# A change to a kernel

A Trainium2 kernel in raw Bass. Each change is traced through the code before it is run; then its result is given, and at the end why.

## The inputs

From the reference program:

~~~python
kernel_name = 'mk_lm_tower_d1_tok_ids768_r4_bb73b2'
~~~

The reference program's inputs, by name, type and shape:

~~~text
x: int32 [64, 128]
L0_tok_emb: float32 [50257, 192]
L0_attn_W_qkv: float32 [192, 4608]
L0_attn_b_qkv: float32 [4608]
L0_attn_W_proj: float32 [1536, 192]
L0_attn_b_proj: float32 [192]
L0_ffn_switch_w: float32 [192, 8]
L0_ffn_switch_b: float32 [8]
L0_ffn_w1: float32 [8, 192, 768]
L0_ffn_b1: float32 [8, 768]
L0_ffn_w2: float32 [8, 768, 192]
L0_ffn_b2: float32 [8, 192]
~~~

## The kernel

This version passes the check below. Parts that the changes do not touch are left out, as marked.

~~~python
from contextlib import ExitStack
import concourse.bass as bass
from concourse import mybir
ALU = mybir.AluOpType
ACT = mybir.ActivationFunctionType
AX = mybir.AxisListType
F32 = mybir.dt.float32
F16 = mybir.dt.float16
BF16 = mybir.dt.bfloat16
I32 = mybir.dt.int32
U16 = mybir.dt.uint16
U8 = mybir.dt.uint8
P = 128
B, T = 64, 128
N = B * T
D = 192
HEADS = 8
HD = HEADS * D
DH = D // 2
GT = T // HEADS
G = N // GT
TG = G // P
CG = P // GT
UNIT = 2
CU = P // UNIT
CHUNKS = (G + 1 + CG - 1) // CG
E = 8
F = 768
FC = F // P
# ... lines 30 to 32 left out
MU = MS * CG
FILLS = 8
# ... lines 35 to 41 stand in the diff
BYTES = BIG + 2
PAY = BYTES + 2 * T
def build(nc, x, emb, w_qkv, b_qkv, w_proj, b_proj, sw, sb_, w1, b1, w2, b2, out):
    ctx = ExitStack()
    with ctx:
        def sb(name, shape, dt=F32):
            return ctx.enter_context(nc.sbuf_tensor(name, shape, dt))
# ... lines 49 to 56 stand in the diff
        AREA = 2 * 3 * HD
        area = sb("area", [P, AREA])
        wqkv_s = area[0:DH + 1, :].rearrange("p (h n) -> p h n", h=2)
# ... lines 60 to 62 left out
        w1_s = sb("w1_s", [DH + 1, 2, E, F])
        w2_s = sb("w2_s", [P, FC, E, D])
        b2_s = sb("b2_s", [E, D])
        WORK = 8192
        work = sb("work", [P, WORK])
        ident = sb("ident", [P, P])
        ident_h = sb("ident_h", [P, P], F16)
# ... lines 70 to 75 stand in the diff
        iota_rb = sb("iota_rb", [P, P], F16)
        iota_1h = sb("iota_1h", [P, P], F16)
        iota_f = sb("iota_f", [P, P])
# ... lines 79 to 127 left out
        mult = sb("mult", [P, 1])
        cur = sb("cur", [P, NCOL])
        cols = sb("cols", [P, CHUNKS + 1, NCOL])
        zl = sb("zl", [P, 1])
        zl_row = sb("zl_row", [GT, P])
        emb_t = sb("emb_t", [P, D])
# ... lines 134 to 147 stand in the diff
        zero0 = sb("zero0", [P, D + 2])
        bz = zero0[:, 0:D]
# ... lines 150 to 153 left out
        banks = [ctx.enter_context(nc.psum_tensor(f"bank{i}", [P, 512], F32)) for i in range(8)]
        mm = banks[0:4]
        ps_s = banks[4:6]
        ps_t = banks[6]
        ps_m = banks[7]
        ps_y = ps_m[:, 0:D]
        ps_x = ps_m[:, D:D + P]
# ... lines 161 to 166 stand in the diff
        ps_from = ps_s[1][:, 0:FROM]
        ps_zl = ps_m[:, 0:1]
        ps_zrow = ps_m[0:GT, 8:8 + P]
# ... lines 170 to 174 left out
        used = [0]
        def cut(base, n):
            a = used[0]
            used[0] += n
            assert used[0] <= base.shape[1]
            return base[:, a:a + n]
# ... lines 181 to 184 left out
        used[0] = 0
# ... lines 186 to 190 left out
        vp = cut(work, CG * D).rearrange("p (g v) -> p g v", g=CG)
        ex = cut(work, CG * P).rearrange("p (g l) -> p g l", g=CG)
        pt = at_k[:, 0:CG * P].rearrange("p (g l) -> p g l", g=CG)
# ... lines 194 to 202 stand in the diff
        tied = cut(area, P // 2).bitcast(F16)
# ... lines 204 to 210 stand in the diff
        kept = cut(area, GT)
        z_out = cut(area, GT)
        v_h = cut(area, 1).bitcast(F16)[:, 0:1]
        sc = cut(area, 24)
        si = cut(area, 4).bitcast(I32)
        acc3 = cut(area, 3)
        add3 = cut(area, 3)
        slot_i = cut(area, 1).bitcast(I32)
# ... lines 219 to 224 stand in the diff
        s_small_in = sem("s_small_in")
        s_w1_in = sem("s_w1_in")
        s_w2_in = sem("s_w2_in")
# ... lines 228 to 269 left out
        s_bx = sem("s_bx")
        s_bx_out = sem("s_bx_out")
        s_z0_mm = sem("s_z0_mm")
        s_bz = sem("s_bz")
        s_fill_out = sem("s_fill_out")
        s_cur = sem("s_cur")
# ... lines 276 to 282 stand in the diff
        s_acc3_mm = sem("s_acc3_mm")
# ... lines 284 to 290 stand in the diff
        s_cz_mm = sem("s_cz_mm")
        s_yo_mm = sem("s_yo_mm")
# ... lines 293 to 299 left out
        s_pool_steps = sem("s_pool_steps")
        block = ctx.enter_context(nc.Block())
# ... lines 302 to 311 stand in the diff
            sp.dma_start(x_i[B:2 * B, :], x).then_inc(s_x_in, 16)
            sp.dma_start(wqkv_s[0:DH, 0, :], w_qkv[0:DH, :]).then_inc(s_wqkv_in, 16)
            sp.dma_start(wqkv_s[0:DH, 1, :], w_qkv[DH:D, :]).then_inc(s_wqkv_in, 16)
# ... lines 315 to 321 stand in the diff
            sp.wait_ge(s_counts, 1)
            n = sp.value_load(counts_i[0:1, 0:1], min_val=1, max_val=CHUNKS)
# ... lines 324 to 345 stand in the diff
        @block.gpsimd
        def _(pool):
            def iota(out_, pattern, base, mult_):
                return pool.iota(out_, pattern, base=base, channel_multiplier=mult_, allow_small_or_imprecise_dtypes=True)
            iota(row_i[:, 0:1], [[0, 1]], 0, 1)
            pool.memset(c128[:, :], 128.0)
            pool.drain().then_inc(s_rows_set, 1)
            iota(ibase[0:B, :], [[1, B]], 1, 0)
            iota(ibase[B:2 * B, :], [[1, B]], 1 + B, 0)
            pool.drain()
# ... lines 356 to 358 left out
            pool.drain()
            pool.memset(reset_g[:, :, 0:1], 0.0)
            pool.affine_select(out=ident_h[:, :], in_=ident_h[:, :], compare_op=ALU.not_equal, fill=1.0, base=0,
                               pattern=[[-1, P]], channel_multiplier=1)
            pool.drain()
            for h in range(2):
                pool.affine_select(out=before_h[B * h:B * (h + 1), :].rearrange("p (h b) -> p h b", h=2),
                                   in_=ones_h[B * h:B * (h + 1), :].rearrange("p (h b) -> p h b", h=2),
                                   compare_op=ALU.is_gt, fill=0.0, base=-h, pattern=[[1, 2], [2, B]], channel_multiplier=-2)
                iota(gid_h[B * h:B * (h + 1), :], [[1, TG]], 1 + TG * h, 2 * TG)
            pool.drain()
            pool.drain().then_inc(s_order, 1)
# ... lines 371 to 373 left out
            iota(iota_ru[:, :], [[1, CU], [0, UNIT]], 1, 0)
            iota(iota_rb[:, :], [[CG, CG], [0, GT]], 1, 0)
# ... lines 376 to 381 stand in the diff
            pool.memset(zero0[:, :], 0.0)
            pool.memset(cz[:, :], 0.0)
            pool.drain()
            pool.memset(halfm[0:CU, :], -2.0)
            pool.memset(halfm[CU:P, :], -1.0)
            pool.drain()
# ... lines 388 to 392 left out
            pool.drain()
            pool.memset(xt[DH:DH + 1, 0, :], 1.0)
            pool.memset(xft[DH:DH + 1, 0, :], 1.0)
            pool.drain()
# ... lines 397 to 399 left out
            pool.affine_select(out=ident[:, :], in_=ident[:, :], compare_op=ALU.not_equal, fill=1.0, base=0,
                               pattern=[[-1, P]], channel_multiplier=1)
            pool.affine_select(out=lead_h[:, :].rearrange("p (h u) -> p h u", h=2), in_=lead_h[:, :].rearrange("p (h u) -> p h u", h=2),
                               compare_op=ALU.not_equal, fill=1.0, base=0, pattern=[[0, 2], [-UNIT, CU]], channel_multiplier=1)
            pool.drain().then_inc(s_consts, 1)
# ... lines 405 to 410 left out
            for k in range(1, MS):
# ... lines 412 to 414 left out
                pool.drain()
            pool.tensor_scalar(slot_of[:, 2:3], slot_of[:, 1:2], -float(CG), None, ALU.mult)
            pool.drain()
            pool.tensor_tensor(slot_of[:, 3:4], slot_of[:, 0:1], slot_of[:, 2:3], ALU.add)
            pool.drain()
            pool.tensor_scalar(units[:, :, :], unit_of[:, :, :], slot_of[:, 3:4], None, ALU.is_equal)
            pool.tensor_scalar(others[:, :, :], others[:, :, :], slot_of[:, 1:2], -1e30, ALU.is_equal, ALU.mult)
            pool.drain()
            pool.tensor_scalar(unit_of[:, :, :], units[:, :, :], -1.0, 1.0, ALU.mult, ALU.add)
            pool.drain()
            pool.tensor_tensor(others[:, :, :], others[:, :, :],
                               unit_of[:, :, :].rearrange("p (o j) k -> p o (j k)", o=1).to_broadcast([MU, MS, P]), ALU.mult)
            pool.drain().then_inc(s_mask, 1)
            def deviation(s, count):
                pool.wait_ge(s_var, count)
                pool.sem_inc(s_pool_steps, 1)
                pool.tensor_scalar(s[:, 9:10], s[:, 7:8], EPS, None, ALU.add)
                pool.drain()
# ... lines 433 to 435 left out
            with pool.Fori(0, n) as c:
                pool.wait_ge(s_id, c + 1)
                pool.sem_inc(s_pool_steps, 1)
# ... lines 439 to 445 stand in the diff
                pool.sem_inc(s_pool_steps, 1)
                pool.wait_ge(s_fill_out, 16 * FILLS)
                pool.indirect_dma_start(out_halves, bass.IndirectOffsetOnAxis(ap=slot_i[:, 0:1], axis=0), yo, None,
# ... lines 449 to 457 left out
            pool.sem_inc(s_pool_steps, 1)
# ... lines 459 to 461 left out
        def _(se):
            se.dma_start(bproj_s[:, :], b_proj.rearrange("(o n) -> o n", o=1)).then_inc(s_small_in, 16)
            se.dma_start(wsw_s[0:DH, :, :], sw.rearrange("(h p) e -> p h e", h=2)).then_inc(s_small_in, 16)
            se.dma_start(wsw_s[DH:DH + 1, 0, :], sb_.rearrange("(o n) -> o n", o=1)).then_inc(s_small_in, 16)
            se.dma_start(wproj_s[:, :, :], w_proj.rearrange("(j p) d -> p j d", p=DH)).then_inc(s_wproj_in, 16)
            se.dma_start(w1_s[0:DH, 0, :, :], w1[:, 0:DH, :].rearrange("e p f -> p e f")).then_inc(s_w1_in, 16)
            x_bytes = x_i.bitcast(U8).rearrange("p (t k) -> p t k", k=4)
            se.wait_ge(s_x_in, 32)
            for t in range(TG):
                se.activation(pay[:, t, BYTES:BYTES + T], x_bytes[:, :, 1], ACT.Copy, scale=256.0)
                last = se.copy(pay[:, t, BYTES + T:PAY], x_bytes[:, :, 0])
# ... lines 473 to 475 left out
            with se.Fori(0, n) as c:
# ... lines 477 to 482 left out
                se.wait_ge(s_act_tiles, c * 9 + 12)
                se.dma_start(v_d, vn).then_inc(s_v_stored, 16)
                for i in range(4):
                    k = 3 + 2 * i
                    se.wait_ge(s_tile_mm, c * 15 + k + 1)
                    se.copy(qt[:, i % 2, :, 4 * (i // 2):4 * (i // 2) + 4, :].rearrange("p g j r -> p j g r"),
                            mm[k % 4][0:DH, :].rearrange("p (j g r) -> p j g r", j=4, g=CG)).then_inc(s_act_tiles, 1)
                se.wait_ge(s_v_stored, c * 16 + 16)
# ... lines 491 to 493 left out
                for half in range(2):
                    se.wait_ge(s_max, c * 2 + half + 1)
                    for g in range(4 * half, 4 * half + 4):
                        last = se.activation(ex[:, g, :], ps_s[half][:, P * (g % 4):P * (g % 4 + 1)], ACT.Exp, bias=sm[:, 1, g:g + 1])
                    last.then_inc(s_exp, 1)
                for half in range(2):
                    se.wait_ge(s_pt_mm, c * 2 + half + 1)
                    se.copy(pt[:, 4 * half:4 * half + 4, :].rearrange("p g a -> p (g a)"), ps_t[:, :]).then_inc(s_pt, 1)
                for i in range(2):
                    k = 11 + 2 * i
                    se.wait_ge(s_tile_mm, c * 15 + k + 1)
                    se.copy(ot[:, 0, :, 64 * i:64 * i + 64].rearrange("p j (g r) -> p g j r", r=GT),
# ... lines 506 to 516 stand in the diff
                    se.copy(yo[:, 4 * i * D:(4 * i + 2) * D], mm[2 * i][:, 0:2 * D]).then_inc(s_yo_act, 1)
            se.wait_ge(s_az, n)
            se.copy(zt[:, 10:GT, :], az[:, :].rearrange("p (r d) -> p r d", r=1).to_broadcast([P, GT - 10, D])).then_inc(s_zt_act, 1)
            se.nop()
        @block.tensor
        def _(pe):
# ... lines 523 to 531 left out
            for t in range(TG):
                last = pe.matmul(ps_s[0][:, 0:3], ones_h[:, :], cls[:, :, t], start=t == 0, stop=t == TG - 1)
            last.then_inc(s_rank_mm, 1)
# ... lines 535 to 537 left out
            def run_idle(k):
                for i in range(k):
                    pe.matmul(mm[3][:, :], ones_h[:, :], pay[:, :, :].rearrange("p t k -> p (t k)")[:, 0:512], start=True, stop=True)
# ... lines 541 to 544 left out
            def bank_left(c, k):
                prev = LEFT[k]
                base = 0 if k < 4 else 1
# ... lines 548 to 555 left out
            with pe.Fori(0, n) as c:
                pe.wait_ge(s_pick, c + 1)
                for t in range(TG):
                    pe.matmul(ps_from, pick[:, t, :], pay[:, t, 0:FROM], start=t == 0, stop=t == TG - 1)
                    last = pe.matmul(ps_row, pick[:, t, :], pay[:, t, FROM:PAY], start=t == 0, stop=t == TG - 1)
# ... lines 561 to 564 left out
                for t in range(TG):
                    last = pe.matmul(ps_zrow, gid_h[:, t:t + 1].to_broadcast([P, GT]), pick_z[:, t, :], start=t == 0, stop=t == TG - 1)
# ... lines 567 to 579 left out
                for i in range(8):
# ... lines 581 to 583 left out
                    for j in range(4):
                        a = which * HD + (4 * jb + j) * D + half * DH
                        o_ = mm[k % 4][0:DH, P * j:P * (j + 1)]
                        pe.matmul(o_, wqkv_s[:, 0, a:a + DH], xt[:, 0, :], start=True, stop=False)
                        last = pe.matmul(o_, wqkv_s[0:DH, 1, a:a + DH], xt[0:DH, 1, :], start=False, stop=True)
# ... lines 589 to 594 left out
                for half in range(2):
                    pe.matmul(ps_s[half][:, :], sides[:, half, :], others[:, :, :].rearrange("p s n -> p (s n)"), start=True, stop=False,
                              skip_group_check=True)
                    for g in range(4 * half, 4 * half + 4):
                        o_ = ps_s[half][:, P * (g % 4):P * (g % 4 + 1)]
                        for h in range(2):
                            last = pe.matmul(o_, qt[:, h, g, :, :].rearrange("p j r -> p (j r)"),
# ... lines 602 to 604 left out
                for half in range(2):
                    pe.wait_ge(s_p, c * 2 + half + 1)
                    pe.wait_ge(s_pt, c * 2 + half + 1)
                    for g in range(4 * half, 4 * half + 4):
                        last = pe.transpose(ps_t[:, P * (g % 4):P * (g % 4 + 1)], ex[:, g, :], ident[:, :])
                    last.then_inc(s_pt_mm, 1)
                pe.wait_ge(s_v_moved, c * 128 + 256)
                for i in range(4):
# ... lines 613 to 616 left out
                    for g in range(4 * gq, 4 * gq + 4):
                        last = pe.matmul(mm[k % 4][0:DH, P * (g % 4):P * (g % 4 + 1)],
                                         vp[:, g, half * DH:(half + 1) * DH], pt[:, g, :], start=True, stop=True)
                    last.then_inc(s_tile_mm, 1)
# ... lines 621 to 625 left out
                for j in range(HEADS):
                    for half in range(2):
                        last = pe.matmul(ps_y, ot[:, half, j, :], wproj_s[:, 2 * j + half, :],
                                         start=False, stop=j == HEADS - 1 and half == 1)
                last.then_inc(s_y_mm, 1)
                run_idle(11)
                pe.wait_ge(s_xf, c + 1)
                turn_rows(xf, ps_x, ps_x2).then_inc(s_xft_mm, 1)
# ... lines 634 to 660 stand in the diff
                    r = 2 * i + a
                    last = pe.matmul(mm[i][:, D * a:D * (a + 1)], lhs[:, 2 * r:2 * r + 2, :].rearrange("p h u -> p (h u)"), rhs,
# ... lines 663 to 700 stand in the diff
                for i in range(4):
                    rows_out(i, sel_k, acc, True).then_inc(s_yo_mm, 1)
            pe.nop()
        @block.vector
        def _(dve):
            def then(ins):
                dve.drain()
# ... lines 708 to 794 left out
            with dve.Fori(0, n) as c:
# ... lines 796 to 837 left out
                for i in range(4):
                    k = 4 + 2 * i
                    dve.wait_ge(s_tile_mm, c * 15 + k + 1)
                    dve.tensor_copy(kt[:, i % 2, :, 4 * (i // 2):4 * (i // 2) + 4, :].rearrange("p g j r -> p j g r"),
                                    mm[k % 4][0:DH, :].rearrange("p (j g r) -> p j g r", j=4, g=CG)).then_inc(s_dve_tiles, 1)
                dve.wait_ge(s_mrow_mm, c + 1)
                dve.tensor_copy(mrow[:, :], ps_t[:, 0:P]).then_inc(s_mrow, 1)
# ... lines 845 to 859 left out
                for i in range(2):
                    k = 12 + 2 * i
                    dve.wait_ge(s_tile_mm, c * 15 + k + 1)
                    dve.tensor_copy(ot[:, 1, :, 64 * i:64 * i + 64].rearrange("p j (g r) -> p g j r", r=GT),
# ... lines 864 to 870 stand in the diff
                dve.wait_ge(s_l_mm, c + 1)
                then(dve.tensor_reduce(rt[:, 0:1], ps_l, AX.X, ALU.max))
                dve.tensor_scalar(rt[:, 1:2], rt[:, 0:1], -1.0, None, ALU.mult)
                dve.tensor_scalar(rt[:, 24:32], ps_l, rt[:, 0:1], float(E), ALU.is_lt, ALU.mult).then_inc(s_lmax, 1)
# ... lines 875 to 885 stand in the diff
                dve.sem_inc(s_bz, 1)
            dve.memset(acc3, 0.0)
# ... lines 888 to 911 stand in the diff
                    then(dve.tensor_scalar(tmp_a, gb, src[:, 2:3], None, ALU.is_gt))
                    then(dve.scalar_tensor_tensor(out=tmp_a, in0=pb, scalar=src[:, 0:1], in1=tmp_a, op0=ALU.is_equal, op1=ALU.mult))
                    then(dve.scalar_tensor_tensor(out=tmp_a, in0=pb, scalar=src[:, 0:1], in1=tmp_a, op0=ALU.is_lt, op1=ALU.add))
# ... lines 915 to 918 left out
                dve.scalar_tensor_tensor(out=tied, in0=rb, scalar=route, in1=tmp_a, op0=ALU.is_equal, op1=ALU.mult).then_inc(s_ahead, 1)
# ... lines 920 to 924 left out
                dve.tensor_scalar(sc[:, 4:5], p0, prob, many, ALU.is_lt, ALU.mult)
                dve.tensor_tensor(tie_p, tie_p, same, ALU.mult)
                then(dve.scalar_tensor_tensor(out=more, in0=more, scalar=float(GT), in1=over_p, op0=ALU.mult, op1=ALU.add))
# ... lines 928 to 938 stand in the diff
                then(dve.tensor_scalar(room, room, -1.0, float(CAP), ALU.mult, ALU.add))
                then(dve.scalar_tensor_tensor(out=paired(kept), in0=halves(ps_t[:, 0:GT]), scalar=room, in1=halves(zrow), op0=ALU.is_lt, op1=ALU.mult))
# ... lines 941 to 943 left out
                lead_ps = ps_t[:, GT + 1:GT + 2]
                dve.wait_ge(s_moved, (n + j) * 16)
# ... lines 946 to 959 stand in the diff
                dve.tensor_scalar(left, tot3[:, 0:1], -1.0, float(CAP), ALU.mult, ALU.add)
                then(dve.tensor_tensor(both, tot3[:, 1:2], mz[:, :], ALU.add))
                then(dve.tensor_scalar(left, left, 0.0, both, ALU.max, ALU.min))
                then(dve.tensor_tensor(si[:, 0:1], left, tot3[:, 2:3], ALU.subtract))
# ... lines 964 to 970 stand in the diff
                                              accum_out=sc[0:GT, 18:19]))
                dve.tensor_scalar(sc[:, 15:16], sc[:, 13:14], -NOWHERE, NOWHERE, ALU.mult, ALU.add)
                dve.tensor_scalar(sc[0:GT, 16:17], pcol[0:GT, :], part[0:GT, :], None, ALU.is_lt)
                then(dve.tensor_scalar(sc[0:GT, 19:20], sc[0:GT, 18:19], float(GT), pcol[0:GT, :], ALU.mult, ALU.add))
                dve.scalar_tensor_tensor(out=zslot_i, in0=sc[:, 13:14], scalar=sc[:, 14:15], in1=sc[:, 15:16], op0=ALU.mult, op1=ALU.add)
# ... lines 976 to 985 stand in the diff
                dve.drain().then_inc(s_az, 1)
                for i in range(2):
                    dve.wait_ge(s_yo_mm, j * 4 + 2 * i + 2)
                    dve.tensor_copy(yo[:, (4 * i + 2) * D:(4 * i + 4) * D], mm[2 * i + 1][:, 0:2 * D]).then_inc(s_yo_dve, 1)
                then(dve.tensor_copy(cur[:, :], cols[:, bass.ds(j + 1, 1), :].rearrange("p o k -> p (o k)")))
                dve.sem_inc(s_cur, 1)
            dve.tensor_copy(zt[:, 0:10, :], az[:, :].rearrange("p (r d) -> p r d", r=1).to_broadcast([P, 10, D])).then_inc(s_zt_dve, 1)
# ... lines 993 to 1009 left out
~~~

## The check

Each version is built for the chip and then run in the instruction-level simulator with its race detector on. The run must end, and the outputs must be finite and agree with the reference within bounds. A version can fail by a data race, a semaphore race, a deadlock, NaN or inf, wrong values, a read of memory that it has not written, or a refusal by the build. The simulator fills memory that was never written with NaN and refuses most reads of bytes that still belong to an earlier tile.

## Change 1, to the kernel above

~~~diff
--- before.py
+++ after.py
@@ -35,7 +35,10 @@
 EPS = 1e-5
 NOWHERE = 65536.0
 PAD = 65535
-NCOL = 24
+NCOL = 28
+TILE = 32
+SLOTS = 12 * TILE
+SPARE = 3
 GID, RANKZ, KIND = GT, GT + 1, GT + 2
 FROM = GT + 4
 BIG = FROM + GT
@@ -49,8 +52,7 @@
         def sem(name):
             return ctx.enter_context(nc.semaphore(name))
         v_d = nc.dram_tensor("v_d", (P, HD), F32, kind="Internal").ap()
-        bx_d = nc.dram_tensor("bx_d", (CHUNKS * P, 2 * D), F32, kind="Internal").ap()
-        xft_d = nc.dram_tensor("xft_d", (CHUNKS * DH, 2 * P), F32, kind="Internal").ap()
+        bx_d = nc.dram_tensor("bx_d", (CHUNKS * P, 2 * D + 1), F32, kind="Internal").ap()
         out_rows = out.rearrange("b t d -> (b t) d")
         out_halves = out.rearrange("b (g r) d -> (b g) (r d)", r=HALF)
         out_groups = out.rearrange("b (g r) d -> (b g) (r d)", r=GT)
@@ -70,6 +72,9 @@
         ones = sb("ones", [P, P])
         ones_h = sb("ones_h", [P, P], F16)
         before_h = sb("before_h", [P, P], F16)
+        lower_h = sb("lower_h", [P, P], F16)
+        iota_s = sb("iota_s", [P, SLOTS], F16)
+        pcol3 = sb("pcol3", [P, 3])
         first = sb("first", [P, P])
         lead_h = sb("lead_h", [P, P], F16)
         iota_ru = sb("iota_ru", [P, P], F16)
@@ -134,14 +139,20 @@
         h_cur = sb("h_cur", [P, D])
         h1 = sb("h1", [P, D])
         xn = sb("xn", [P, D])
-        bx = sb("bx", [P, 2 * D + 2])
+        bx = sb("bx", [P, 2 * D + 3])
         xf = bx[:, 0:D]
-        bm = bx[:, D:2 * D]
+        bm = bx[:, D + 1:2 * D + 1]
+        bx_p = bx[:, 2 * D + 1:2 * D + 2]
+        bx_r = bx[:, 2 * D + 2:2 * D + 3]
         xt = sb("xt", [DH + 1, 2, P])
         xft = sb("xft", [DH + 1, 2, P])
         st = sb("st", [P, 12])
         st2 = sb("st2", [P, 12])
         rt = sb("rt", [P, 40])
+        onehot = sb("onehot", [P, E], F16)
+        spill = sb("spill", [P, 4, E])
+        place_s = sb("place_s", [P, 6])
+        extra_i = sb("extra_i", [1, SPARE], I32)
         sm = sb("sm", [P, 4, CG])
         mrow = sb("mrow", [P, P])
         mdiag = sb("mdiag", [P, P])
@@ -161,6 +172,10 @@
         ps_x2 = ps_m[:, D + P:D + 2 * P]
         ps_l = ps_m[:, D + 2 * P:D + 2 * P + E]
         ps_z0 = ps_m[:, 0:D + 2]
+        ps_cum = ps_t[:, 0:E]
+        ps_cnt = ps_t[:, E:2 * E]
+        ps_o = ps_m[:, 0:D]
+        ps_acc = ps_s[0][:, 0:D]
         ps_rank = ps_m[:, 0:3 * TG]
         ps_tot = ps_m[:, 32:35]
         ps_row = ps_t[:, 0:PAY - FROM]
@@ -194,9 +209,14 @@
         ot = at_q[0:DH, :].rearrange("p (h j t) -> p h j t", h=2, j=HEADS)
         used[0] = 0
         hg = cut(area, 2 * F).rearrange("p (a f) -> p a f", a=2)
+        ht = cut(area, F).rearrange("p (f s) -> p f s", f=FC)
+        xs = cut(area, 2 * SLOTS)[0:DH + 1, :].rearrange("p (h s) -> p h s", h=2)
+        perm = cut(area, SLOTS)
+        back = cut(area, 3 * P).rearrange("p (g t) -> p g t", g=3)
+        o_sb = cut(area, 3 * D).rearrange("p (g d) -> p g d", g=3)
+        xp = cut(area, D)
         acc = cut(area, D)
         yo = cut(area, HALF * D)
-        zt = cut(area, GT * D).rearrange("p (r d) -> p r d", r=GT)
         sel_b = cut(area, GT * CU).rearrange("p (s u) -> p s u", s=GT)
         sel_k = cut(area, GT * CU).rearrange("p (s u) -> p s u", s=GT)
         ahead = cut(area, P // 2).bitcast(F16)
@@ -204,7 +224,6 @@
         tmp_a = cut(area, P)
         tmp_b = cut(area, P)
         src = cut(area, 8)
-        w8 = cut(area, E)
         turned_e = cut(area, P)[0:E, :]
         zexc = cut(area, GT // 2).bitcast(F16)
         zinc = cut(area, GT)
@@ -219,6 +238,10 @@
         zslot_i = cut(area, 1).bitcast(I32)
         bslot_i = cut(area, 1).bitcast(I32)
         zsel = cut(area, P)[0:GT, :]
+        used[0] = 0
+        w1_x = cut(work, SPARE * 2 * F)[0:DH + 1, :].rearrange("p (t h f) -> p t h f", t=SPARE, h=2)
+        w2_x = cut(work, SPARE * FC * D).rearrange("p (t f d) -> p t f d", t=SPARE, f=FC)
+        zt = work[:, 0:GT * D].rearrange("p (r d) -> p r d", r=GT)
         s_x_in = sem("s_x_in")
         s_wqkv_in = sem("s_wqkv_in")
         s_wproj_in = sem("s_wproj_in")
@@ -276,7 +299,23 @@
         s_cur_in = sem("s_cur_in")
         s_turn_mm = sem("s_turn_mm")
         s_onehot = sem("s_onehot")
-        s_b2_mm = sem("s_b2_mm")
+        s_route = sem("s_route")
+        s_cnt_mm = sem("s_cnt_mm")
+        s_perm = sem("s_perm")
+        s_extra = sem("s_extra")
+        s_xs_mm = sem("s_xs_mm")
+        s_xs_act = sem("s_xs_act")
+        s_xs_dve = sem("s_xs_dve")
+        s_back = sem("s_back")
+        s_w1_x = sem("s_w1_x")
+        s_w2_x = sem("s_w2_x")
+        s_ht_mm = sem("s_ht_mm")
+        s_ht_act = sem("s_ht_act")
+        s_ht_dve = sem("s_ht_dve")
+        s_o_act = sem("s_o_act")
+        s_o_dve = sem("s_o_dve")
+        s_acc_mm = sem("s_acc_mm")
+        s_act_steps = sem("s_act_steps")
         s_ahead = sem("s_ahead")
         s_ahead_mm = sem("s_ahead_mm")
         s_acc3 = sem("s_acc3")
@@ -284,7 +323,6 @@
         s_h_mm = sem("s_h_mm")
         s_hg = sem("s_hg")
         s_o_mm = sem("s_o_mm")
-        s_o_read = sem("s_o_read")
         s_sel_b = sem("s_sel_b")
         s_sel_k = sem("s_sel_k")
         s_c = sem("s_c")
@@ -302,10 +340,9 @@
         @block.sync
         def _(sp):
             sp.sem_inc(s_v_moved, 128)
-            sp.sem_inc(s_bx_out, 32)
+            sp.sem_inc(s_bx_out, 16)
             sp.sem_inc(s_pt, 1)
-            sp.sem_inc(s_cur_in, 32)
-            sp.sem_inc(s_o_read, 2)
+            sp.sem_inc(s_cur_in, 16)
             sp.sem_inc(s_yo_act, 2)
             sp.sem_inc(s_yo_dve, 2)
             sp.dma_start(x_i[0:B, :], x).then_inc(s_x_in, 16)
@@ -315,7 +352,8 @@
             sp.dma_start(wqkv_s[DH:DH + 1, 0, :], b_qkv.rearrange("(o n) -> o n", o=1)).then_inc(s_wqkv_in, 16)
             sp.wait_ge(s_moved, 16)
             sp.dma_start(w1_s[0:DH, 1, :, :], w1[:, DH:D, :].rearrange("e p f -> p e f")).then_inc(s_w1_in, 16)
-            sp.dma_start(w1_s[DH:DH + 1, 0, :, :], b1.rearrange("(o e) f -> o e f", o=1)).then_inc(s_w1_in, 16)
+            for h in range(2):
+                sp.dma_start(w1_s[DH:DH + 1, h, :, :], b1.rearrange("(o e) f -> o e f", o=1)).then_inc(s_w1_in, 16)
             sp.dma_start(b2_s[:, :], b2).then_inc(s_w2_in, 16)
             for f in range(FC):
                 sp.dma_start(w2_s[:, f, :, :], w2.rearrange("e (c p) d -> c p e d", p=P)[f]).then_inc(s_w2_in, 16)
@@ -324,22 +362,20 @@
             with sp.Fori(0, n) as c:
                 sp.wait_ge(s_bx, c + 1)
                 sp.sem_inc(s_sp_steps, 1)
-                sp.dma_start(bx_d[bass.ds(c * P, P), :], bx[:, 0:2 * D]).then_inc(s_bx_out, 16)
-                sp.dma_start(xft_d[bass.ds(c * DH, DH), :], xft[0:DH, :, :].rearrange("p h t -> p (h t)")).then_inc(s_bx_out, 16)
+                sp.dma_start(bx_d[bass.ds(c * P, P), :], bx[:, 0:2 * D + 1]).then_inc(s_bx_out, 16)
             sp.wait_ge(s_bz, n)
             sp.sem_inc(s_sp_steps, 1)
             for i in range(FILLS):
                 rows = N // FILLS
                 sp.dma_start(out_rows[i * rows:(i + 1) * rows, :].rearrange("(p r) d -> p r d", p=P),
                              bz.rearrange("p (r d) -> p r d", r=1).to_broadcast([P, rows // P, D])).then_inc(s_fill_out, 16)
-            sp.wait_ge(s_bx_out, n * 32 + 32)
+            sp.wait_ge(s_bx_out, n * 16 + 16)
             sp.sem_inc(s_sp_steps, 1)
             with sp.Fori(0, n) as j:
                 sp.wait_ge(s_yo_mm, j * 4 + 4)
                 sp.sem_inc(s_sp_steps, 1)
-                sp.dma_start(bx[:, 0:2 * D], bx_d[bass.ds(j * P, P), :]).then_inc(s_cur_in, 16)
-                sp.dma_start(xft[0:DH, :, :].rearrange("p h t -> p (h t)"), xft_d[bass.ds(j * DH, DH), :]).then_inc(s_cur_in, 16)
-            sp.wait_ge(s_cur_in, n * 32 + 32)
+                sp.dma_start(bx[:, 0:2 * D + 1], bx_d[bass.ds(j * P, P), :]).then_inc(s_cur_in, 16)
+            sp.wait_ge(s_cur_in, n * 16 + 16)
             sp.sem_inc(s_sp_steps, 1)
             sp.wait_ge(s_fill_out, 16 * FILLS)
             sp.nop()
@@ -376,6 +412,11 @@
             iota(iota_1h[:, :], [[1, P]], 1, 0)
             iota(iota_c[:, :, :], [[0, 2], [1, T]], 1, 0)
             iota(iota_f[:, :], [[1, P]], 0, 0)
+            iota(iota_s[:, :], [[1, SLOTS]], 0, 0)
+            iota(pcol3[:, :], [[P, 3]], 0, 1)
+            pool.memset(bx[:, D:D + 1], 1.0)
+            pool.affine_select(out=lower_h[:, :], in_=ones_h[:, :], compare_op=ALU.is_gt, fill=0.0, base=0,
+                               pattern=[[1, P]], channel_multiplier=-1)
             iota(pcol[:, :], [[0, 1]], 0, 1)
             pool.memset(m16[:, :], 0.0)
             pool.memset(flags[:, :], 0.0)
@@ -439,7 +480,14 @@
                 pool.indirect_dma_start(emb_t[:, :], None, emb, bass.IndirectOffsetOnAxis(ap=idi[:, 0:1], axis=0)).then_inc(s_moved, 16)
                 deviation(st, c * 2 + 1)
                 deviation(st2, c * 2 + 2)
+            pool.wait_ge(s_w2_in, 16 * (FC + 1))
             with pool.Fori(0, n) as j:
+                pool.wait_ge(s_extra, j + 1)
+                pool.sem_inc(s_pool_steps, 1)
+                for t in range(SPARE):
+                    e = pool.value_load(extra_i[0:1, t:t + 1], min_val=0, max_val=E - 1)
+                    last = pool.tensor_copy(w2_x[:, t, :, :], w2_s[:, :, bass.ds(e, 1), :].rearrange("p f e d -> p f (e d)"))
+                last.then_inc(s_w2_x, 1)
                 pool.wait_ge(s_yo_act, j * 2 + 4)
                 pool.sem_inc(s_pool_steps, 1)
                 pool.wait_ge(s_yo_dve, j * 2 + 4)
@@ -506,11 +554,37 @@
                             mm[k % 4][0:DH, :].rearrange("p (g j r) -> p g j r", g=4, j=HEADS)).then_inc(s_act_tiles, 1)
                 se.wait_ge(s_lmax, c + 1)
                 se.activation(rt[:, 8:16], ps_l, ACT.Exp, bias=rt[:, 1:2], accum_out=rt[:, 2:3]).then_inc(s_lexp, 1)
+            def spare_first(t):
+                e = se.value_load(extra_i[0:1, t:t + 1], min_val=0, max_val=E - 1)
+                return se.copy(w1_x[:, t, :, :], w1_s[:, :, bass.ds(e, 1), :].rearrange("p h e f -> p h (e f)"))
+            def gelu(j, g):
+                for i in range(2):
+                    se.wait_ge(s_h_mm, j * 6 + 2 * g + i + 1)
+                    se.activation(hg[:, g % 2, 384 * i:384 * (i + 1)], mm[2 * (g % 2) + i][:, 0:384], ACT.Gelu).then_inc(s_hg, 1)
+            def hidden_turned(j, g, parts):
+                for i in range(parts):
+                    se.wait_ge(s_ht_mm, j * 6 + 2 * g + i + 1)
+                    se.copy(ht[:, 3 * i:3 * i + 3, :].rearrange("p f s -> p (f s)"), ps_s[i][:, 0:384]).then_inc(s_ht_act, 1)
+            def out_stored(j, g):
+                se.wait_ge(s_o_mm, j * 3 + g + 1)
+                se.copy(o_sb[:, g, :], ps_o).then_inc(s_o_act, 1)
+            se.wait_ge(s_w1_in, 64)
             with se.Fori(0, n) as j:
-                for e in range(E):
-                    for i in range(2):
-                        se.wait_ge(s_h_mm, j * 16 + 2 * e + i + 1)
-                        se.activation(hg[:, e % 2, 384 * i:384 * (i + 1)], mm[2 * (e % 2) + i][:, 0:384], ACT.Gelu).then_inc(s_hg, 1)
+                se.wait_ge(s_xs_mm, j + 1)
+                se.copy(xs[0:DH, 0, :], ps_s[0][0:DH, 0:SLOTS]).then_inc(s_xs_act, 1)
+                se.wait_ge(s_extra, j + 1)
+                se.sem_inc(s_act_steps, 1)
+                for t in range(SPARE - 1):
+                    spare_first(t)
+                gelu(j, 0)
+                spare_first(SPARE - 1).then_inc(s_w1_x, 1)
+                hidden_turned(j, 0, 2)
+                gelu(j, 1)
+                gelu(j, 2)
+                out_stored(j, 0)
+                hidden_turned(j, 1, 2)
+                out_stored(j, 1)
+                hidden_turned(j, 2, 1)
                 se.wait_ge(s_moved, (n + j) * 16)
                 for i in range(2):
                     se.wait_ge(s_yo_mm, j * 4 + 2 * i + 1)
@@ -634,27 +708,43 @@
                 pe.wait_ge(s_xft, c + 1)
                 pe.matmul(ps_l, xft[:, 0, :], wsw_s[:, 0, :], start=True, stop=False)
                 pe.matmul(ps_l, xft[0:DH, 1, :], wsw_s[0:DH, 1, :], start=False, stop=True).then_inc(s_l_mm, 1)
+                run_idle(5)
+                pe.wait_ge(s_route, c + 1)
+                pe.matmul(ps_cum, lower_h[:, :], onehot[:, :], start=True, stop=True)
+                pe.matmul(ps_cnt, ones_h[:, :], onehot[:, :], start=True, stop=True).then_inc(s_cnt_mm, 1)
+                pe.wait_ge(s_bx, c + 1)
+                pe.matmul(ps_z0, first[:, :], bx[:, D + 1:2 * D + 3], start=True, stop=True).then_inc(s_z0_mm, 1)
                 run_idle(8)
-                pe.wait_ge(s_bx, c + 1)
-                pe.matmul(ps_z0, first[:, :], bx[:, D:2 * D + 2], start=True, stop=True).then_inc(s_z0_mm, 1)
-            pe.wait_ge(s_w1_in, 48)
+            pe.wait_ge(s_w1_in, 64)
             pe.wait_ge(s_w2_in, 16 * (FC + 1))
-            def hidden(j, e):
+            def first_of(g, t, h, i):
+                k_ = DH + h
+                fs = slice(384 * i, 384 * (i + 1))
+                return w1_s[0:k_, h, 4 * g + t, fs] if g < 2 else w1_x[0:k_, t, h, fs]
+            def second_of(g, t, f):
+                return w2_s[:, f, 4 * g + t, :] if g < 2 else w2_x[:, t, f, :]
+            def tiles(g):
+                return 4 if g < 2 else SPARE
+            def hidden(g):
                 for i in range(2):
-                    if e > 1:
-                        pe.wait_ge(s_hg, j * 16 + 2 * (e - 2) + i + 1)
-                    bank = mm[2 * (e % 2) + i]
+                    bank = mm[2 * (g % 2) + i]
+                    for h in range(2):
+                        for t in range(tiles(g)):
+                            a = P * g + TILE * t
+                            last = pe.matmul(bank[TILE * t:TILE * (t + 1), 0:384], xs[0:DH + h, h, a:a + TILE], first_of(g, t, h, i),
+                                             start=h == 0, stop=h == 1)
+                    last.then_inc(s_h_mm, 1)
+            def turn_hidden(j, g):
+                for i in range(2):
+                    pe.wait_ge(s_hg, j * 6 + 2 * g + i + 1)
                     for f in range(3):
-                        fs = slice(P * (3 * i + f), P * (3 * i + f + 1))
-                        o_ = bank[:, P * f:P * (f + 1)]
-                        pe.matmul(o_, w1_s[:, 0, e, fs], xft[:, 0, :], start=True, stop=False)
-                        last = pe.matmul(o_, w1_s[0:DH, 1, e, fs], xft[0:DH, 1, :], start=False, stop=True)
-                    last.then_inc(s_h_mm, 1)
-            def expert_out(j, e):
-                pe.wait_ge(s_hg, j * 16 + 2 * e + 2)
-                pe.wait_ge(s_o_read, j * 8 + e + 1)
+                        last = pe.transpose(ps_s[i][:, P * f:P * (f + 1)], hg[:, g % 2, P * (3 * i + f):P * (3 * i + f + 1)], ident[:, :])
+                    last.then_inc(s_ht_mm, 1)
+            def expert_out(g):
                 for f in range(FC):
-                    last = pe.matmul(ps_s[e % 2][:, 0:D], hg[:, e % 2, P * f:P * (f + 1)], w2_s[:, f, e, :], start=f == 0, stop=f == FC - 1)
+                    for t in range(tiles(g)):
+                        last = pe.matmul(ps_o[TILE * t:TILE * (t + 1), :], ht[:, f, TILE * t:TILE * (t + 1)], second_of(g, t, f),
+                                         start=f == 0, stop=f == FC - 1)
                 last.then_inc(s_o_mm, 1)
             def rows_out(i, lhs, rhs, opened):
                 for a in range(2):
@@ -663,38 +753,51 @@
                                      start=not opened and a == 0, stop=opened, skip_group_check=True)
                 return last
             with pe.Fori(0, n) as j:
-                pe.wait_ge(s_cur_in, j * 32 + 32)
+                pe.wait_ge(s_cur_in, j * 16 + 16)
                 pe.wait_ge(s_yo_act, j * 2 + 2)
                 pe.wait_ge(s_yo_dve, j * 2 + 2)
-                hidden(j, 0)
+                pe.wait_ge(s_perm, j + 1)
+                pe.matmul(ps_s[0][0:DH, 0:SLOTS], bx[:, 0:DH], perm, start=True, stop=True)
+                pe.matmul(ps_s[1][0:DH + 1, 0:SLOTS], bx[:, DH:D + 1], perm, start=True, stop=True).then_inc(s_xs_mm, 1)
                 pe.wait_ge(s_cur, j + 1)
-                for i in range(3):
-                    last = pe.transpose(ps_t[:, P * i:P * (i + 1)], cur[:, i:i + 1].to_broadcast([P, P]), ident[:, :])
+                for i, k in enumerate((0, 1, 2, 24)):
+                    last = pe.transpose(ps_t[:, P * i:P * (i + 1)], cur[:, k:k + 1].to_broadcast([P, P]), ident[:, :])
                 last.then_inc(s_turn_mm, 1)
-                hidden(j, 1)
-                pe.wait_ge(s_onehot, j + 1)
-                pe.matmul(ps_m[:, 0:D], turned_e[:, :], b2_s[:, :], start=True, stop=True).then_inc(s_b2_mm, 1)
-                expert_out(j, 0)
-                hidden(j, 2)
+                pe.wait_ge(s_xs_act, j + 1)
+                pe.wait_ge(s_xs_dve, j + 1)
+                hidden(0)
+                hidden(1)
+                turn_hidden(j, 0)
+                pe.wait_ge(s_w1_x, j + 1)
+                hidden(2)
+                pe.wait_ge(s_ht_act, j * 5 + 2)
+                expert_out(0)
                 pe.wait_ge(s_ahead, j + 1)
                 pe.matmul(ps_t[:, 0:GT], tied[:, :], zexc[:, :], start=True, stop=True)
                 pe.matmul(ps_t[:, GT:GT + 1], ahead[:, :], ones_h[:, 0:1], start=True, stop=True)
                 pe.matmul(ps_t[:, GT + 1:GT + 2], lead_h[:, :], v_h[:, :], start=True, stop=True).then_inc(s_ahead_mm, 1)
-                expert_out(j, 1)
-                hidden(j, 3)
+                turn_hidden(j, 1)
+                pe.wait_ge(s_ht_act, j * 5 + 4)
+                pe.wait_ge(s_o_act, j * 2 + 1)
+                expert_out(1)
                 pe.wait_ge(s_acc3, j + 1)
                 pe.matmul(ps_t[:, GT + 2:GT + 5], ones[:, :], acc3, start=True, stop=True).then_inc(s_acc3_mm, 1)
-                expert_out(j, 2)
-                for e in range(4, E):
-                    hidden(j, e)
-                    expert_out(j, e - 1)
+                turn_hidden(j, 2)
                 pe.wait_ge(s_sel_b, j + 1)
-                pe.wait_ge(s_hg, j * 16 + 14)
-                rows_out(0, sel_b, bm, False)
-                rows_out(1, sel_b, bm, False)
-                expert_out(j, E - 1)
-                rows_out(2, sel_b, bm, False)
-                rows_out(3, sel_b, bm, False)
+                for i in range(4):
+                    rows_out(i, sel_b, bm, False)
+                pe.wait_ge(s_w2_x, j + 1)
+                pe.wait_ge(s_ht_act, j * 5 + 5)
+                pe.wait_ge(s_ht_dve, j + 1)
+                pe.wait_ge(s_o_act, j * 2 + 2)
+                expert_out(2)
+                pe.wait_ge(s_onehot, j + 1)
+                pe.wait_ge(s_back, j + 1)
+                pe.matmul(ps_acc, turned_e[:, :], b2_s[:, :], start=True, stop=False)
+                pe.matmul(ps_acc, back[:, 0, :], o_sb[:, 0, :], start=False, stop=False)
+                pe.matmul(ps_acc, back[:, 1, :], o_sb[:, 1, :], start=False, stop=False)
+                pe.wait_ge(s_o_dve, j + 1)
+                pe.matmul(ps_acc, back[:, 2, :], o_sb[:, 2, :], start=False, stop=True).then_inc(s_acc_mm, 1)
                 pe.wait_ge(s_c, j + 1)
                 pe.wait_ge(s_sel_k, j + 1)
                 pe.matmul(ps_m[:, 256:256 + D], first[:, :], acc, start=True, stop=True).then_inc(s_cz_mm, 1)
@@ -864,7 +967,7 @@
                                     mm[k % 4][0:DH, :].rearrange("p (g j r) -> p g j r", g=4, j=HEADS)).then_inc(s_dve_tiles, 1)
                 dve.wait_ge(s_y_mm, c + 1)
                 then(dve.tensor_tensor(h1[:, :], h_cur[:, :], ps_y, ALU.add))
-                dve.wait_ge(s_bx_out, c * 32 + 32)
+                dve.wait_ge(s_bx_out, c * 16 + 16)
                 norm(xf, h1[:, :], st2, c * 2 + 2).then_inc(s_xf, 1)
                 dve.wait_ge(s_xft_mm, c + 1)
                 turned(xft).then_inc(s_xft, 1)
@@ -875,11 +978,31 @@
                 dve.drain()
                 then(dve.tensor_tensor(rt[:, 24:32], rt[:, 24:32], iota_f[:, 0:E], ALU.add))
                 then(dve.tensor_reduce(cur[:, 1:2], rt[:, 24:32], AX.X, ALU.min))
-                dve.tensor_copy(bx[:, 2 * D + 1:2 * D + 2], cur[:, 1:2])
+                dve.tensor_scalar(onehot[:, :], iota_f[:, 0:E], cur[:, 1:2], None, ALU.is_equal).then_inc(s_route, 1)
+                dve.tensor_copy(bx_r, cur[:, 1:2])
                 dve.wait_ge(s_lexp, c + 1)
                 then(dve.reciprocal(cur[:, 0:1], rt[:, 2:3]))
-                dve.tensor_copy(bx[:, 2 * D:2 * D + 1], cur[:, 0:1])
+                dve.tensor_copy(bx_p, cur[:, 0:1])
                 dve.scalar_tensor_tensor(out=bm, in0=xf, scalar=cur[:, 0:1], in1=h1[:, :], op0=ALU.mult, op1=ALU.add).then_inc(s_bx, 1)
+                base, spare_base, at_s, jump, shift, offs_s = (place_s[:, k:k + 1] for k in range(6))
+                more_t, upto, below, part_s = (spill[:, k, :] for k in range(4))
+                dve.tensor_scalar(base, cur[:, 1:2], float(TILE), None, ALU.mult)
+                dve.tensor_scalar(spare_base, cur[:, 1:2], -float(TILE), float(TILE * (E - 1)), ALU.mult, ALU.add)
+                dve.wait_ge(s_cnt_mm, c + 1)
+                then(dve.tensor_scalar(more_t, ps_cnt, float(TILE), None, ALU.is_gt))
+                then(dve.scalar_tensor_tensor(out=more_t, in0=ps_cnt, scalar=float(2 * TILE), in1=more_t, op0=ALU.is_gt, op1=ALU.add))
+                dve.scalar_tensor_tensor(out=part_s, in0=ps_cum, scalar=1.0, in1=onehot[:, :], op0=ALU.mult, op1=ALU.mult, accum_out=at_s)
+                then(dve.scalar_tensor_tensor(out=more_t, in0=ps_cnt, scalar=float(3 * TILE), in1=more_t, op0=ALU.is_gt, op1=ALU.add))
+                then(dve.tensor_tensor_scan(upto, ones[:, 0:E], more_t, 0.0, ALU.mult, ALU.add))
+                then(dve.tensor_tensor(below, upto, more_t, ALU.subtract))
+                then(dve.scalar_tensor_tensor(out=part_s, in0=below, scalar=float(TILE), in1=onehot[:, :], op0=ALU.mult, op1=ALU.mult, accum_out=jump))
+                then(dve.tensor_tensor(shift, jump, spare_base, ALU.add))
+                then(dve.scalar_tensor_tensor(out=offs_s, in0=at_s, scalar=float(TILE), in1=shift, op0=ALU.is_ge, op1=ALU.mult))
+                then(dve.scalar_tensor_tensor(out=cur[:, 24:25], in0=at_s, scalar=base, in1=offs_s, op0=ALU.add, op1=ALU.add))
+                for t in range(SPARE):
+                    last = dve.scalar_tensor_tensor(out=part_s, in0=upto, scalar=t + 0.5, in1=ones[:, 0:E], op0=ALU.is_lt, op1=ALU.mult,
+                                                    accum_out=cur[:, 25 + t:26 + t])
+                    dve.drain()
                 dve.tensor_copy(cols[:, bass.ds(c + 1, 1), :].rearrange("p o k -> p (o k)"), cur[:, :])
                 dve.wait_ge(s_z0_mm, c + 1)
                 then(dve.scalar_tensor_tensor(out=zero0[:, :], in0=ps_z0, scalar=cur[:, 7:8], in1=zero0[:, :], op0=ALU.mult, op1=ALU.add))
@@ -888,24 +1011,26 @@
             dve.drain().then_inc(s_cur, 1)
             prob, route, gid, many, zb, us, lead = (cur[:, k:k + 1] for k in range(7))
             zrow = cur[:, 8:8 + GT]
-            pb, rb, gb = (ps_t[:, P * i:P * (i + 1)] for i in range(3))
+            pb, rb, gb, sb_t = (ps_t[:, P * i:P * (i + 1)] for i in range(4))
             def paired(a):
                 return a.rearrange("p (r h) -> p h r", h=2)
             def halves(a):
                 return a.rearrange("p (h r) -> p h r", h=2)
-            def add_expert(j, e):
-                dve.drain()
-                dve.wait_ge(s_o_mm, j * 8 + e + 1)
-                return dve.scalar_tensor_tensor(out=acc, in0=ps_s[e % 2][:, 0:D], scalar=w8[:, e:e + 1], in1=acc, op0=ALU.mult, op1=ALU.add)
             with dve.Fori(0, n) as j:
-                dve.tensor_scalar(w8, iota_f[:, 0:E], route, prob, ALU.is_equal, ALU.mult)
+                dve.tensor_scalar(perm, iota_s[:, :], cur[:, 24:25], None, ALU.is_equal).then_inc(s_perm, 1)
+                dve.tensor_scalar(extra_i[:, :], cur[0:1, 25:25 + SPARE], float(E - 1), None, ALU.min).then_inc(s_extra, 1)
                 dve.tensor_copy(v_h, lead)
                 dve.tensor_copy(paired(z_out), halves(zrow))
                 dve.memset(ahead, 0.0)
                 then(dve.tensor_tensor_scan(zinc, over(ones[:, 0:1], [GT]), zrow, 0.0, ALU.mult, ALU.add))
                 dve.tensor_tensor(zexc, zinc, zrow, ALU.subtract)
+                dve.wait_ge(s_xs_mm, j + 1)
+                dve.tensor_copy(xs[:, 1, :], ps_s[1][0:DH + 1, 0:SLOTS]).then_inc(s_xs_dve, 1)
                 dve.wait_ge(s_turn_mm, j + 1)
                 dve.tensor_scalar(turned_e, rb[0:E, :], pcol[0:E, :], None, ALU.is_equal).then_inc(s_onehot, 1)
+                for g in range(3):
+                    last = dve.tensor_scalar(back[:, g, :], sb_t, pcol3[:, g:g + 1], None, ALU.is_equal)
+                last.then_inc(s_back, 1)
                 dve.drain()
                 with dve.Fori(0, n) as c:
                     then(dve.tensor_copy(src, cols[:, bass.ds(c + 1, 1), 0:8].rearrange("p o k -> p (o k)")))
@@ -928,11 +1053,8 @@
                 dve.tensor_tensor(more, more, same, ALU.mult)
                 dve.tensor_tensor(add3[:, 0:1], sc[:, 4:5], same, ALU.mult)
                 dve.tensor_tensor(add3[:, 1:2], tie_p, many, ALU.mult)
-                dve.wait_ge(s_cur_in, j * 32 + 32)
-                dve.wait_ge(s_b2_mm, j + 1)
-                then(dve.tensor_tensor(acc, ps_m[:, 0:D], xf, ALU.subtract))
-                dve.tensor_scalar(acc, acc, prob, None, ALU.mult)
-                add_expert(j, 0).then_inc(s_o_read, 1)
+                dve.wait_ge(s_cur_in, j * 16 + 16)
+                dve.tensor_scalar(xp, xf, prob, None, ALU.mult)
                 dve.wait_ge(s_ahead_mm, j + 1)
                 room = sc[:, 5:6]
                 then(dve.tensor_tensor(room, ps_t[:, GT:GT + 1], more, ALU.add))
@@ -946,14 +1068,11 @@
                 dve.tensor_scalar(sc[:, 7:8], lead_ps, 0.0, NOWHERE, ALU.is_equal, ALU.mult)
                 then(dve.tensor_scalar(sc[:, 8:9], lead_ps, 2.0, halfm[:, :], ALU.mult, ALU.add))
                 dve.tensor_tensor(slot_i, sc[:, 7:8], sc[:, 8:9], ALU.add).then_inc(s_acc3, 1)
-                add_expert(j, 1).then_inc(s_o_read, 1)
                 units_b = iota_f[:, 0:CU].rearrange("p (o u) -> p o u", o=1).to_broadcast([P, GT, CU])
                 dve.scalar_tensor_tensor(out=sel_b, in0=units_b, scalar=us, in1=over(z_out.rearrange("p (s o) -> p s o", o=1), [GT, CU]),
                                          op0=ALU.is_equal, op1=ALU.mult).then_inc(s_sel_b, 1)
-                add_expert(j, 2).then_inc(s_o_read, 1)
                 dve.scalar_tensor_tensor(out=sel_k, in0=units_b, scalar=us, in1=over(kept.rearrange("p (s o) -> p s o", o=1), [GT, CU]),
                                          op0=ALU.is_equal, op1=ALU.mult).then_inc(s_sel_k, 1)
-                add_expert(j, 3).then_inc(s_o_read, 1)
                 dve.wait_ge(s_acc3_mm, j + 1)
                 tot3 = ps_t[:, GT + 2:GT + 5]
                 left, both, whole, part = (sc[:, k:k + 1] for k in (9, 10, 11, 12))
@@ -964,7 +1083,6 @@
                 dve.tensor_scalar(si[:, 1:2], si[:, 0:1], 4, None, ALU.arith_shift_right)
                 then(dve.tensor_scalar(si[:, 2:3], si[:, 0:1], GT - 1, None, ALU.bitwise_and))
                 then(dve.tensor_copy(sc[:, 11:13], si[:, 1:3]))
-                add_expert(j, 4).then_inc(s_o_read, 1)
                 dve.tensor_scalar(sc[:, 13:14], pcol[:, :], whole, None, ALU.is_lt)
                 dve.tensor_scalar(sc[:, 14:15], zl[:, :], -1.0, None, ALU.add)
                 then(dve.scalar_tensor_tensor(out=zsel, in0=iota_f[0:GT, :], scalar=whole[0:GT, :], in1=zl_row[:, :], op0=ALU.is_equal, op1=ALU.mult,
@@ -976,10 +1094,12 @@
                 dve.tensor_scalar(sc[0:GT, 17:18], sc[0:GT, 16:17], -NOWHERE, NOWHERE, ALU.mult, ALU.add)
                 then(dve.tensor_scalar(sc[0:GT, 19:20], sc[0:GT, 19:20], -float(GT), None, ALU.add))
                 dve.scalar_tensor_tensor(out=bslot_i[0:GT, :], in0=sc[0:GT, 16:17], scalar=sc[0:GT, 19:20], in1=sc[0:GT, 17:18], op0=ALU.mult, op1=ALU.add)
-                add_expert(j, 5).then_inc(s_o_read, 1)
-                add_expert(j, 6).then_inc(s_o_read, 1)
-                add_expert(j, 7).then_inc(s_o_read, 1)
-                dve.drain().then_inc(s_c, 1)
+                dve.wait_ge(s_ht_mm, j * 6 + 6)
+                dve.tensor_copy(ht[:, 3:6, :].rearrange("p f s -> p (f s)"), ps_s[1][:, 0:384]).then_inc(s_ht_dve, 1)
+                dve.wait_ge(s_o_mm, j * 3 + 3)
+                dve.tensor_copy(o_sb[:, 2, :], ps_o).then_inc(s_o_dve, 1)
+                dve.wait_ge(s_acc_mm, j + 1)
+                dve.scalar_tensor_tensor(out=acc, in0=ps_acc, scalar=prob, in1=xp, op0=ALU.mult, op1=ALU.subtract).then_inc(s_c, 1)
                 dve.wait_ge(s_cz_mm, j + 1)
                 then(dve.scalar_tensor_tensor(out=cz[:, :], in0=ps_m[:, 256:256 + D], scalar=cur[:, 7:8], in1=cz[:, :], op0=ALU.mult, op1=ALU.add))
                 dve.tensor_tensor(az[:, :], cz[:, :], bz, ALU.add)
~~~

### Trace

1. Hunks in order.
- Constants: NCOL 24→28, TILE=32, SLOTS=384, SPARE=3.
- DRAM: `bx_d` rows become 385 wide, `xft_d` goes.
- New SBUF: `lower_h`, `iota_s`, `pcol3`, `onehot`, `spill`, `place_s`, `extra_i`; `bx` gains a ones column at D, `bm` shifts to D+1.
- PSUM names: `ps_cum`, `ps_cnt` in `ps_t`; `ps_o` in `ps_m`; `ps_acc` in `ps_s[0]`.
- `area` re-cut with `ht`, `xs`, `perm`, `back`, `o_sb`, `xp`; `work` re-used for `w1_x`, `w2_x`, `zt`.
- Semaphores: about seventeen added, `s_b2_mm` and `s_o_read` dropped.
- SP: second b1 load, one DMA per chunk each way. Pool: new constants, spare w2 copies. ACT: spare w1 copies, new loop. PE and DVE: routing counts, gathered experts, new sum.

2. Space. `area` is 2·3·1536 = 9216. Cuts: hg 1536, ht 768 (2304), xs 768 (3072), perm 384 (3456), back 384 (3840), o_sb 576 (4416), xp and acc (4800), yo 1536 (6336), sel_b and sel_k 2048 (8384), ahead, tied, tmp_a, tmp_b 384 (8768), src 8, turned_e 128 (8904), zexc 8, zinc 16, kept and z_out 32 (8960), then 38 small columns and zsel 128: 9126, which fits. `work`: 4608 + 3456 = 8064 of 8192. New sb tensors and the wider `cols`, `cur` and `bx` add about 2.3 KB per partition. The whole SBUF total cannot be formed, since declarations are left out.

3. Routing arithmetic. `lower_h` keeps ones where m−k > 0, so `ps_cum` is an exclusive rank. For rank below 32 the slot is 32e+rank. For rank 32 or more, 32e + rank + 32·below + 224 − 32e = 256 + 32·below + (rank−32). Can more than 3 spare tiles be needed? Four need at least 132 tokens (33·4) or likewise with larger counts; a chunk has 128. A count of 128 gives exactly three. The largest slot is 351. `extra_i` t counts experts with upto ≤ t, capped at 7. fp16 holds 0..383 exactly.

4. Bias row. `bx[:, DH:D + 1]` has 97 columns, the last being ones, so row 96 of `ps_s[1]` is 1 for an occupied slot. `first_of` uses K=96 for h=0 and 97 for h=1, so b1 must be in h=1; the new SP loop loads both h. ACT's `spare_first` copies row 96 of both h, both written. `xs` row 96 of h=0 is unwritten but never read. The count 64 is four DMAs: one from ACT, one plus two from SP.

5. Phase one on PE and DVE. `ps_cum` and `ps_cnt` share bank `ps_t`, each start and stop in one matmul; the Trainium skill's PSUM page says the second start clears bits, not data, so the first result survives. `s_route` is incremented on the write of `onehot`. Its rewrite at c+1 follows DVE's `s_cnt_mm` wait at c. PE's next write to `ps_t` follows `s_pick` c+2; the line that increments it is left out. `at_s`, `jump`, `offs_s` all have a drain before use.

6. Chunk transfers. `s_bx_out` starts at 16; at c DVE waits c·16+16, so DMA c−1 is complete. The load side starts at 16: j=0 uses chunk n−1 still in `bx`, j=1 needs 32 and uses the load issued after `s_yo_mm` ≥ 4. One DMA is in flight, so a partial count cannot mislead. The load's overwrite of `bx` follows PE's last read, and DVE's `xp` read precedes `s_c`, which PE waited for. Column D travels with the 385 columns.

7. PSUM in loop j, mm banks. hidden(0) uses mm[0], mm[1]; hidden(1) mm[2], mm[3]; hidden(2) mm[0], mm[1] again. Was gelu(0) done reading? `turn_hidden(j, 0)` waits s_hg 6j+1 and 6j+2 first. gelu(2) writes hg half 0 after s_h_mm 6j+5, which PE signals after transposing half 0. rows_out comes after turn_hidden(2) waited 6j+6. The next j waits on yo_act and yo_dve 2j+2, preset to 2.

8. Quadrant groups. In hidden, four groups are open together in one bank, outputs at partitions 0, 32, 64, 96. Does each start destroy a neighbour's sum? The skill's PSUM page makes the zero region bank × written quadrant, so each start touches only its own 32 partitions. Tile output start partitions are legal column tiles. For g=2, partitions 96–127 of mm[0] and ps_o keep values of g=0 and g=1: finite and written. `ht` columns 96–127 are not used, and `back[:, 2, :]` there compares with 352..383, always zero.

9. ps_s banks. xs copies: ACT takes ps_s[0], DVE ps_s[1]; both waited before hidden(0), thus before turn_hidden(0). turn_hidden(1) follows s_ht_act 5j+2, turn_hidden(2) follows 5j+4. For g=2 ACT moves ps_s[0] (5j+5) and DVE ps_s[1]. Could these writes of `ht` hit expert_out(1)? s_ht_mm 6j+5 and 6j+6 come after expert_out(1) in PE order, and the skill states that matmuls complete in program order. ps_acc is written after 5j+5 was seen, so its bank is free.

10. ps_m bank. expert_out(1) waits s_o_act 2j+1, expert_out(2) 2j+2, DVE copies the third and the last ps_acc matmul waits s_o_dve. `cz` writes ps_m after s_c. PE's next touch of ps_m follows s_perm of the next trip, after DVE's cz read.

11. Spare weights. w1_x: ACT writes after s_xs_mm j+1, hence after PE's hidden(2) of j−1; at j=0 after all phase-one use of `work`. The first two copies carry no increment, the third does, and ACT is strict FIFO. w2_x: Pool writes after s_extra j+1, behind DVE's s_acc_mm of j−1. Pool's core split is harmless: the copies are independent and completion needs all cores. `extra_i` is rewritten only after s_acc_mm, which needs s_w1_x and s_w2_x. `zt` lies over w1_x; both writers follow s_az or s_cz_mm of the last trip.

12. Deadlock test. DVE waits s_ahead_mm; PE gets there through gelu(0), w1_x and ht copies, all ACT, none needing later DVE work. ACT gelu(2) needs hidden(2), which needs only s_w1_x, already given. PE's expert_out(2) needs DVE's ht copy, whose own waits (s_acc3_mm, s_ht_mm 6j+6) precede it on PE. No cycle.

13. Values. acc = prob·(b2 + expert) − prob·xf, equal to the old (b2 − xf)·prob + weighted sum. `ps_z0` reads bm, p, r as one run of D+2, as earlier.

14. Forecast: no fault survives. The riskiest access is DVE's and ACT's split write of `ht` for g=2, closed by the s_ht_mm 6j+5 and 6j+6 waits with s_ht_act 5j+5 and s_ht_dve on PE. What remains is the unformed SBUF total and the left-out `s_pick` line.

Verdict before the run: it passes the check (chance of passing: 77 in 100).

### Result

The version failed with a data race.

~~~text
RaceCondition: Single-core race (core 0)
READ(area) without proper synchronization with prior op WRITE(area) which is DVE instruction #185, but this READ is only synchronized with DVE instructions through #184.
Prior Instruction I-1557 : DVE TensorTensor out=[dt.float32@area_set+8964:[[9216, 128], [1, 1]]] in=[dt.float32@area_set+8964:[[9216, 128], [1, 1]], dt.float32@area_set+8961:[[9216, 128], [1, 1]]] op=AluOpType.mult 
Current Instruction I-1567 : DVE TensorTensor wait:S[s_ahead_mm]>=R[DVE_tmp_1506] out=[dt.float32@area_set+8966:[[9216, 128], [1, 1]]] in=[dt.float32@bank6_set+16:[[512, 128], [1, 1]], dt.float32@area_set+8964:[[9216, 128], [1, 1]]] op=AluOpType.add 
~~~

## Trying a fix

The message says that the DVE add writing `room` (I-1567) read column 8964 of `area`, which is `more`, while the multiply I-1557, DVE #185, that wrote it was synchronised only through #184. That write is `dve.tensor_tensor(more, more, same, ALU.mult)`. After it come the two `add3` writes, the wait on `s_cur_in`, the new `xp` line and the wait on `s_ahead_mm`. PE signals the latter after `s_ahead`, which DVE raised before #185, so it cannot cover that write. The old code had `then(...)` around its first `acc` line, and `add_expert` drained too; the change replaced both by a bare `xp` write. A repair must supply a drain, or a wait whose chain covers the write, between #185 and the read. Wrapping the `xp` line restores it where it stood and covers `add3` and `xp` as well. Each later printed reader that lost an `add_expert` drain still has a `then` between it and its producer.

~~~diff
--- before.py
+++ after.py
@@ -1055,5 +1055,5 @@
                 dve.tensor_tensor(add3[:, 1:2], tie_p, many, ALU.mult)
                 dve.wait_ge(s_cur_in, j * 16 + 16)
-                dve.tensor_scalar(xp, xf, prob, None, ALU.mult)
+                then(dve.tensor_scalar(xp, xf, prob, None, ALU.mult))
                 dve.wait_ge(s_ahead_mm, j + 1)
                 room = sc[:, 5:6]
~~~

The drain finishes `more`, both `add3` columns and `xp` before the `room` add starts. It adds no semaphore count, no space and no wait on another engine, so no deadlock comes with it. The remaining risk is a second fault hidden by the early stop: the rest of the gathered-expert loop has not been run, and the left-out lines around `acc3` may have leaned on a removed drain. The printed chains look closed. Chance of passing: 83 in 100.

The patched version passed the check.

The run confirms that the missing order between the `more` write and the `room` read was the fault, and shows no second fault behind it; the patched version was not run on a chip. The patch cures the fault. A drain placed straight after the `more` write would also do. The forecast's worry about the left-out `acc3` lines did not come true.

## Why change 1 failed

The rule comes from the message: a DVE read of bytes that DVE wrote needs a drain, or a wait whose chain covers the write. Program order on the one engine is not enough.

Before the change, the drains of the first `acc` line and of `add_expert(j, 0)` protected these lines.

On a chip, harm is unlikely (not run). The Trainium skill's VectorE page says a same-engine read-after-write can be stale, but that one intervening DVE op removed it where measured; here there are three. The same page says AWS's compiler still wants a semaphore.

The trace in hindsight. No step checked DVE's own order in this gap; step 6 looked at the `xp` product only as a read of `bx`. Step 1 reduced the DVE hunks to "routing counts, gathered experts, new sum" and never listed the drains deleted with `add_expert` and with the first `acc` line. Step 12 followed DVE to `s_ahead_mm` only for deadlock, and step 14 then declared that "no fault survives".

Step 5 did make the drain check for `at_s`, `jump` and `offs_s`; the same check was owed here, and the printed hunk was enough for it.

Step 3 also miscounts: four spare tiles can arise from 130 tokens (65 + 65, or 97 + 33), not at least 132. That still exceeds 128, so its conclusion holds. Step 2's column sum agrees with the message's offsets. The patched version passed, so the rest of the trace's verdict stood in the check.

To carry over. When a change removes or replaces instructions that carried a `drain` in a raw Bass DVE stream, list each plain write before the gap and each read after it, and check that a drain or a wait covering that write remains. A wait on another engine counts only if its chain starts at or after the write.
